# A change to a kernel

A Trainium2 kernel in Tile for eight cores. Each change is traced through the code before it is run; then its result is given, and at the end why.

## The inputs

From the reference program:

~~~python
kernel_name = 'mk_sandwich_d1_jaxref_r8_5f4898'
~~~

The reference program's inputs, by name, type and shape, before any split over the cores:

~~~text
L0_attn_hidden_states: bfloat16 [8, 256, 256]
L0_attn_in_proj_w: bfloat16 [10304, 256]
L0_attn_conv_w: bfloat16 [6144, 4]
L0_attn_conv_b: bfloat16 [6144]
L0_attn_dt_bias: bfloat16 [64]
L0_attn_A_log: bfloat16 [64]
L0_attn_D: bfloat16 [64]
L0_attn_norm_w: bfloat16 [4096]
L0_attn_out_proj_w: bfloat16 [256, 4096]
L0_ffn_gate_w: bfloat16 [8, 256]
L0_ffn_expert_fc1: bfloat16 [8, 176, 256]
L0_ffn_expert_fc2: bfloat16 [8, 176, 256]
L0_ffn_expert_proj: bfloat16 [8, 256, 176]
L0_ffn_shared_fc1: bfloat16 [704, 256]
L0_ffn_shared_fc2: bfloat16 [704, 256]
L0_ffn_shared_proj: bfloat16 [256, 704]
L0_ffn_shared_gate_w: bfloat16 [1, 256]
~~~

## The kernel

This version passes the check below. Parts that the changes do not touch are left out, as marked.

~~~python
import concourse.bass as bass
import concourse.tile as tile
from concourse import mybir
from concourse.masks import make_identity
from concourse.kernels.custom_comms.mesh import (
    tile_mesh_allgather_device,
    tile_mesh_alltoall_device,
)
ACT = mybir.ActivationFunctionType
ALU = mybir.AluOpType
BF = mybir.dt.bfloat16
F32 = mybir.dt.float32
ALL = ("core_a", "core_b", "hbm")
GROUPS = [list(range(8))]
EPS = 1e-5
NB, L, HID = 8, 256, 256
H_LOC, P_HD = 8, 64
CH = H_LOC * P_HD
NPH = 4
BPP = NB // NPH
F_E, F_S = 176, 88
NCH = 17
# ... lines 23 to 36 left out
def bc(ap, axis, n):
    a = ap.unsqueeze(axis)
    shape = list(a.shape)
    shape[axis] = n
    return a.to_broadcast(shape)
class Kernel:
# ... lines 43 to 46 left out
    def loads(self):
        nc, i, c = self.nc, self.i, self.cp
        pid = nc.partition_id()
        x = i["hidden_states"]
        self.xin = [c.tile([128, 4, HID], BF, name=f"xin{p}") for p in range(NPH)]
        def load_x(p, eng):
            eng.dma_start(
                out=self.xin[p][:],
                in_=x[BPP * p : BPP * (p + 1)].rearrange("b (j p) c -> p (b j) c", p=128),
            )
        load_x(0, nc.sync)
        w, cw, cb = i["in_proj_w"], i["conv_w"], i["conv_b"]
# ... lines 59 to 91 stand in the diff
        for n, key in enumerate(("dt_bias", "A_log", "D")):
            nc.scalar.dma_start(out=self.small[:, n, :], in_=i[key][:].partition_broadcast(128))
        self.wo_nat = c.tile([128, 2, CH], BF, name="wo_nat")
        nc.sync.dma_start(
# ... lines 96 to 98 left out
        nc.scalar.dma_start(out=self.nw_in[:], in_=i["norm_w"][:].rearrange("(a p) -> p a", p=128))
        self.fcn = c.tile([88, 2, 3, HID], BF, name="fcn")
        for w_, (e, s) in enumerate((("expert_fc1", "shared_fc1"), ("expert_fc2", "shared_fc2"))):
            nc.sync.dma_start(
# ... lines 103 to 109 stand in the diff
        )
        nc.sync.dma_start(out=self.prn[:, 1408:2112], in_=i["shared_proj"][:, :])
# ... lines 112 to 136 stand in the diff
        nc.gpsimd.memset(self.tri[:], 1.0)
        nc.gpsimd.affine_select(
            out=self.tri[:], in_=self.tri[:], compare_op=ALU.is_ge, fill=0.0,
            base=0, pattern=[[1, 128]], channel_multiplier=-1,
        )
        self.negm = c.tile([128, 128], BF, name="negm")
        nc.gpsimd.memset(self.negm[:], 0.0)
        nc.gpsimd.affine_select(
            out=self.negm[:], in_=self.negm[:], compare_op=ALU.is_ge, fill=-1e30,
            base=0, pattern=[[-1, 128]], channel_multiplier=1,
        )
        self.id4 = c.tile([128, 4, 128], BF, name="id4")
        nc.gpsimd.tensor_copy(out=self.id4[:], in_=bc(self.ident[:], 1, 4))
        self.ones32 = c.tile([128, 128], F32, name="ones32")
        nc.gpsimd.memset(self.ones32[:], 1.0)
        self.onesb = c.tile([128, 32], BF, name="onesb")
# ... lines 153 to 166 stand in the diff
        nc.gpsimd.memset(self.sel[:], 1.0)
        e = self.sel[:, 0:1408]
        nc.gpsimd.affine_select(
            out=e, in_=e, compare_op=ALU.is_ge, fill=0.0, base=0,
            pattern=[[1, 1408]], channel_multiplier=-F_E,
        )
        nc.gpsimd.affine_select(
            out=e, in_=e, compare_op=ALU.is_gt, fill=0.0, base=F_E,
            pattern=[[-1, 1408]], channel_multiplier=F_E,
        )
        s = self.sel[:, 1408:2112]
        nc.gpsimd.affine_select(
            out=s, in_=s, compare_op=ALU.is_ge, fill=0.0, base=-8,
            pattern=[[0, 704]], channel_multiplier=1,
        )
    def small_consts(self):
# ... lines 183 to 190 left out
        nc.vector.tensor_scalar_mul(out=dh[:], in0=self.small[:, 2, :], scalar1=0.5)
        self.DI = c.tile([128, 8, 128], BF, name="DI")
        nc.gpsimd.tensor_tensor(
            out=self.DI[:], in0=bc(self.ident[:], 1, 8), in1=bc(dh[:], 2, 128), op=ALU.mult
# ... lines 195 to 221 stand in the diff
        for k in range(2):
            nc.tensor.transpose(
# ... lines 224 to 238 stand in the diff
        ps = self.ps.tile([128, 4, HID], BF, name="g", bufs=2)
        for ct in range(4):
            for a in range(2):
                nc.tensor.transpose(
                    out=ps[:, ct, a * 128 : (a + 1) * 128],
                    in_=self.wo_nat[:, a, ct * 128 : (ct + 1) * 128], identity=self.ident[:],
                )
        for ct in range(4):
# ... lines 247 to 250 left out
    def ffn_weights(self):
        tc, nc, c = self.tc, self.nc, self.cp
        mE = c.tile([128, 4, F_E], BF, name="mE")
        mS = c.tile([128, 4, F_S], BF, name="mS")
# ... lines 255 to 266 left out
        mP = c.tile([128, NCH, 32], BF, name="mP")
        ps = self.ps.tile([128, NCH, 32], BF, name="g", bufs=2)
# ... lines 269 to 277 left out
        ps = self.ps.tile([128, 2, 10], BF, name="g", bufs=2)
        for k in range(2):
            nc.tensor.transpose(
                out=ps[:, k, 0:9], in_=self.gnat[:, k * 128 : (k + 1) * 128], identity=self.ident[0:9, 0:9]
            )
        nc.vector.tensor_copy(out=self.gT[:], in_=ps[:, :, 0:9])
# ... lines 284 to 300 stand in the diff
        mv = w.tile([128, 4, 2], F32, name="mv", bufs=2)
        rs = w.tile([128, 4], F32, name="rs", bufs=2)
        hn = w.tile([128, 4, HID], BF, name="hn", bufs=2)
        xin = self.xin[p]
        for t in range(4):
            nc.vector.bn_stats(out=st[:, t, :], in_=xin[:, t, :])
# ... lines 307 to 325 stand in the diff
        nc = self.nc
# ... lines 327 to 374 stand in the diff
        nc, c = self.nc, self.cp
        nt = NPH * 2 * BPP
        ps = self.ps.tile([128, nt, 8], F32, name="y", bufs=2)
        for p in range(NPH):
            for jt in range(2):
                for b in range(BPP):
                    t = (p * 2 + jt) * BPP + b
# ... lines 382 to 388 stand in the diff
        v = c.tile(sh, F32, name="dt_v")
        nc.vector.tensor_tensor(out=v[:], in0=ps[:], in1=bc(self.dtb[:], 1, nt), op=ALU.add)
        na = c.tile(sh, F32, name="dt_na")
        nc.vector.scalar_tensor_tensor(out=na[:], in0=v[:], scalar=-1.0, in1=v[:], op0=ALU.mult, op1=ALU.min)
# ... lines 393 to 395 left out
        nc.scalar.activation(out=l[:], in_=e[:], func=ACT.Ln, bias=1.0)
        dt = c.tile(sh, F32, name="dt")
        nc.vector.scalar_tensor_tensor(out=dt[:], in0=v[:], scalar=0.0, in1=l[:], op0=ALU.max, op1=ALU.add)
        self.dA = c.tile(sh, F32, name="dA")
        nc.vector.tensor_tensor(out=self.dA[:], in0=dt[:], in1=bc(self.negA[:], 1, nt), op=ALU.mult)
        self.dth = c.tile(sh, F32, name="dth")
# ... lines 402 to 429 stand in the diff
            pt = self.ps.tile([128, 3, 2, 128], BF, name="g", bufs=2)
            for kind in range(3):
# ... lines 432 to 438 stand in the diff
    def mix(self, p):
        nc, w, P = self.nc, self.work, self.P[p]
        bcT, xs = P["bcT"], P["xs"]
        CB = P["CB"] = w.tile([128, BPP, 3, 128], BF, name="cb", bufs=2)
        for b in range(BPP):
            ps = self.ps.tile([128, 3, 128], F32, name="g", bufs=2)
            nc.tensor.matmul(
                out=ps[:, 0:2, :], lhsT=bcT[:, 0, b, 0:128], rhs=bcT[:, 1, b, :], start=True, stop=True
            )
            nc.tensor.matmul(
                out=ps[:, 2, :], lhsT=bcT[:, 0, b, 128:256], rhs=bcT[:, 1, b, 128:256], start=True, stop=True
            )
            nc.scalar.mul(out=CB[:, b], in_=ps[:], mul=0.25)
            yield
        xdt = P["xdt"] = w.tile([128, 2, BPP, CH], BF, name="xdt", bufs=2)
        for jt in range(2):
            for b in range(BPP):
                nc.gpsimd.tensor_tensor(
                    out=xdt[:, jt, b, :].rearrange("p (h e) -> p h e", h=8),
                    in0=xs[:, jt, b, :].rearrange("p (h e) -> p h e", h=8),
                    in1=bc(self.dth[:, (p * 2 + jt) * BPP + b, :], 2, P_HD), op=ALU.mult,
                )
        yield
    def stage_b(self, p):
        nc, w, P = self.nc, self.work, self.P[p]
        RLT, CB, xs, xdt, sz = P["RLT"], P["CB"], P["xs"], P["xdt"], P["sz"]
        M1, M0 = [], {}
        d = [self.ps.tile([128, BPP, 2, 128], F32, name="d", bufs=4) for _ in range(4)]
        for b in range(BPP):
            for s in range(2):
                for q in range(4):
                    r = slice(32 * q, 32 * q + 9)
                    nc.tensor.matmul(
# ... lines 472 to 479 stand in the diff
            m = w.tile([128, BPP, 2, 128], BF, name="M1", bufs=4)
            nc.vector.tensor_tensor(out=m[:], in0=e[:], in1=bc(CB[:, :, 2, :], 2, 2), op=ALU.mult)
            M1.append(m)
        yield
        y2 = w.tile([128, 4, BPP, L], BF, name="y2", bufs=1)
        yg = w.tile([128, 4, BPP, L], BF, name="yg", bufs=1)
        def decays(b):
            M0[b] = []
            d = [self.ps.tile([128, 2, L], F32, name="d", bufs=4) for _ in range(4)]
            for s in range(2):
                for q in range(4):
                    r = slice(32 * q, 32 * q + 9)
                    nc.tensor.matmul(
# ... lines 493 to 502 stand in the diff
                m = w.tile([128, 2, L], BF, name="M0", bufs=8)
                nc.vector.tensor_tensor(
                    out=m[:], in0=e[:], in1=bc(CB[:, b, 0:2, :].rearrange("p j i -> p (j i)"), 1, 2), op=ALU.mult
                )
                M0[b].append(m)
        def outputs(b, cp):
            yp = self.ps.tile([128, 2, L], F32, name="y", bufs=2)
            for cc in range(2):
                ct = 2 * cp + cc
# ... lines 512 to 538 left out
        for c in range(3):
# ... lines 540 to 549 left out
            dst = pay[:, :, c].rearrange("p r b t -> p b r t")
            src = ps[:].rearrange("p b (r t) -> p b r t", t=32)
            if c == 0:
                nc.vector.tensor_copy(out=dst, in_=src)
            else:
                nc.scalar.copy(out=dst, in_=src)
            yield
        rx = P["rx"] = self.work.tile([128, 8, 3 * BPP * 32], BF, name="rx", bufs=3)
# ... lines 558 to 568 stand in the diff
                    o = ps[tp, c * 128 : (c + 1) * 128] if c < 2 else ps[tp, 256:257]
                    nc.tensor.matmul(
                        out=o, lhsT=v[:, s, c, :], rhs=self.ident[:] if c < 2 else self.meancol[:],
# ... lines 572 to 649 stand in the diff
                        nc.tensor.matmul(
                            out=pp[0:n, a, :], lhsT=fcw(2 * which + k, (g0 + a) * 128, n), rhs=hT[:, k, :],
                            start=(k == 0), stop=(k == 1),
                        )
            for a in range(ng):
                nc.tensor.matmul(
# ... lines 656 to 665 stand in the diff
            nc.vector.scalar_tensor_tensor(
                out=u[o], in0=th[o], scalar=1.0, in1=p1[o], op0=ALU.add, op1=ALU.mult
            )
# ... lines 669 to 675 stand in the diff
            nc.tensor.matmul(
# ... lines 677 to 700 stand in the diff
        with tc.tile_pool(name="const", bufs=1) as self.cp, tc.tile_pool(name="work", bufs=2) as self.work, \
# ... lines 702 to 754 stand in the diff
~~~

## The check

Each version is built for the chip and then run in the instruction-level simulator with its race detector on. The run must end, and the outputs must be finite and agree with the reference within bounds. A version can fail by a data race, a semaphore race, a deadlock, NaN or inf, wrong values, a read of memory that it has not written, or a refusal by the build. The simulator fills memory that was never written with NaN and refuses most reads of bytes that still belong to an earlier tile. Tile gives a tile its slot at its first write; tiles of one tag take their slots in the order in which the code first writes them, while other ready work may be reordered; a deadlock over slots is found when the kernel is built.

## Change 1, to the kernel above

~~~diff
--- before.py
+++ after.py
@@ -59,33 +59,32 @@
         self.wnat = c.tile([128, 10, HID], BF, name="wnat")
         self.wdt_nat = c.tile([8, HID], BF, name="wdt_nat")
         self.cw = c.tile([128, 6, 4], BF, name="cw")
-        self.cbr = c.tile([1, 6 * 128], BF, name="cbr")
+        self.cbn = c.tile([128, 2], BF, name="cbn")
+        nc.scalar.dma_start(
+            out=self.wnat[:, 8:10, :],
+            in_=w[8192:10240, :].rearrange("(n r) c -> r n c", n=2)[bass.ds(pid * 128, 128)],
+        )
+        nc.sync.dma_start(
+            out=self.wnat[:, 0:4, :],
+            in_=w[bass.ds(4096 + pid * 512, 512), :].rearrange("(a p) c -> p a c", p=128),
+        )
         nc.scalar.dma_start(
             out=self.cw[:, 4:6, :],
             in_=cw[4096:6144, :].rearrange("(n r) k -> r n k", n=2)[bass.ds(pid * 128, 128)],
         )
-        nc.sync.dma_start(
-            out=self.wnat[:, 8:10, :],
-            in_=w[8192:10240, :].rearrange("(n r) c -> r n c", n=2)[bass.ds(pid * 128, 128)],
+        nc.scalar.dma_start(
+            out=self.cbn[:], in_=cb[4096:6144].rearrange("(n r) -> r n", n=2)[bass.ds(pid * 128, 128)],
         )
         nc.scalar.dma_start(
             out=self.cw[:, 0:4, :],
             in_=cw[bass.ds(pid * 512, 512), :].rearrange("(a p) k -> p a k", p=128),
         )
-        nc.sync.dma_start(
-            out=self.wnat[:, 0:4, :],
-            in_=w[bass.ds(4096 + pid * 512, 512), :].rearrange("(a p) c -> p a c", p=128),
-        )
-        nc.scalar.dma_start(
-            out=self.cbr[:, 512:768].rearrange("o (n r) -> o n r", n=2),
-            in_=cb[4096:6144].rearrange("(n r) -> n r", n=2)[:, bass.ds(pid * 128, 128)].unsqueeze(0),
-        )
-        nc.scalar.dma_start(out=self.cbr[:, 0:512], in_=cb[bass.ds(pid * 512, 512)].unsqueeze(0))
-        nc.sync.dma_start(out=self.wdt_nat[:], in_=w[bass.ds(10240 + pid * 8, 8), :])
+        nc.scalar.dma_start(out=self.brow[0:1, :], in_=cb[bass.ds(pid * 512, 512)].unsqueeze(0))
         nc.sync.dma_start(
             out=self.wnat[:, 4:8, :],
             in_=w[bass.ds(pid * 512, 512), :].rearrange("(a p) c -> p a c", p=128),
         )
+        nc.sync.dma_start(out=self.wdt_nat[:], in_=w[bass.ds(10240 + pid * 8, 8), :])
         for p in range(1, NPH):
             load_x(p, nc.sync)
         self.small = c.tile([128, 3, 8], BF, name="small_in")
@@ -103,7 +102,7 @@
                 out=self.fcn[:, w_, 0:2, :], in_=i[e][0].rearrange("(a p) c -> p a c", p=88)
             )
             nc.sync.dma_start(out=self.fcn[:, w_, 2, :], in_=i[s][:, :])
-        self.prn = c.tile([32, 2112], BF, name="prn")
+        self.prn = self.work.tile([32, 2112], BF, name="f_hh", bufs=1)
         nc.sync.dma_start(
             out=self.prn[:, 0:1408].rearrange("p (e f) -> p e f", e=8),
             in_=i["expert_proj"].rearrange("e c f -> c e f"),
@@ -112,25 +111,28 @@
         self.gnat = c.tile([9, HID], BF, name="gnat")
         nc.sync.dma_start(out=self.gnat[0:8, :], in_=i["gate_w"][:, :])
         nc.sync.dma_start(out=self.gnat[8:9, :], in_=i["shared_gate_w"][:, :])
-        self.xres = []
-        for h in range(2):
-            t = c.tile([128, HID], BF, name=f"xres{h}")
-            for bl in range(4):
-                nc.sync.dma_start(
-                    out=t[bl * 32 : (bl + 1) * 32, :],
-                    in_=x[4 * h + bl, bass.ds(pid * 32, 32), :],
-                )
-            self.xres.append(t)
+        self.xres = c.tile([64, NPH, HID], BF, name="xres")
+        xr = x.rearrange("(p n) l c -> n l p c", n=2)
+        for n in range(2):
+            nc.sync.dma_start(
+                out=self.xres[32 * n : 32 * n + 32], in_=xr[n][bass.ds(pid * 32, 32)],
+            )
     def consts(self):
         nc, c = self.nc, self.cp
         self.ident = c.tile([128, 128], BF, name="ident")
         make_identity(nc, self.ident[:])
         self.mhalf = c.tile([128, 4], F32, name="mhalf")
         nc.vector.memset(self.mhalf[:], -0.5)
-        self.onesr = c.tile([1, 512], BF, name="onesr")
-        nc.vector.memset(self.onesr[:], 1.0)
-        self.hnT = c.tile([128, 2, NB, 3 + L], BF, name="hnT")
-        nc.vector.memset(self.hnT[:, :, :, 0:3], 0.0)
+        self.hnT = c.tile([128, 2, NB, L], BF, name="hnT")
+        self.xraw = c.tile([128, 4, BPP, 3 + L], BF, name="xraw")
+        nc.vector.memset(self.xraw[:, :, :, 0:3], 0.0)
+        self.bcraw = c.tile([128, 2, BPP, 3 + L], BF, name="bcraw")
+        nc.vector.memset(self.bcraw[:, :, :, 0:3], 0.0)
+        self.brow = c.tile([128, CH], BF, name="brow")
+        nc.vector.memset(self.brow[:], 0.0)
+        self.orow = c.tile([128, 128], BF, name="orow")
+        nc.vector.memset(self.orow[:], 0.0)
+        nc.vector.memset(self.orow[0:1, :], 1.0)
     def consts2(self):
         nc, c = self.nc, self.cp
         self.tri = c.tile([128, 128], F32, name="tri")
@@ -153,14 +155,11 @@
         nc.gpsimd.memset(self.onesb[:], 1.0)
         self.meancol = c.tile([128, 1], BF, name="meancol")
         nc.gpsimd.memset(self.meancol[:], 1.0 / (32 * 4096))
-        self.RL = []
-        for n in range(2):
-            t = c.tile([128, 4, 3, 4, 32], BF, name=f"RL{n}")
-            nc.gpsimd.memset(t[:], 0.0)
-            nc.gpsimd.memset(t[:, :, 0, :, 6:9], 1.0)
-            nc.gpsimd.memset(t[:, :, 1, :, 0:3], 1.0)
-            nc.gpsimd.memset(t[:, :, 2, :, 3:6], 1.0)
-            self.RL.append(t)
+        self.RL = c.tile([128, 8, 3, 4, 32], BF, name="RL")
+        nc.gpsimd.memset(self.RL[:], 0.0)
+        nc.gpsimd.memset(self.RL[:, :, 0, :, 6:9], 1.0)
+        nc.gpsimd.memset(self.RL[:, :, 1, :, 0:3], 1.0)
+        nc.gpsimd.memset(self.RL[:, :, 2, :, 3:6], 1.0)
     def consts3(self):
         nc, c = self.nc, self.cp
         self.sel = c.tile([9, 2112], BF, name="sel")
@@ -195,27 +194,30 @@
         )
         self.nw = c.tile([128, 4], F32, name="nw")
         nc.vector.tensor_scalar_mul(out=self.nw[:], in0=self.nw_in[:], scalar1=0.5)
-    def conv_weights(self, chunks):
+    def wtrans(self, name, src, n, tag, eng):
+        nc = self.nc
+        t = self.cp.tile([128, 2, n * 128], BF, name=name)
+        ps = self.ps.tile([128, 2, n * 128], BF, name=tag, bufs=2)
+        for k in range(2):
+            for a in range(n):
+                nc.tensor.transpose(
+                    out=ps[:, k, a * 128 : (a + 1) * 128],
+                    in_=self.wnat[:, src + a, k * 128 : (k + 1) * 128], identity=self.ident[:],
+                )
+        eng(out=t[:], in_=ps[:])
+        return t
+    def conv_taps(self):
         nc, c = self.nc, self.cp
-        for a in chunks:
-            src = a if a < 4 else a + 4
-            dg = self.work.tile([128, 4, 128], BF, name="dg", bufs=3)
-            eng = nc.gpsimd if a in (1, 3) else nc.vector
-            eng.tensor_tensor(
-                out=dg[:], in0=bc(self.ident[:], 1, 4), in1=bc(self.cw[:, a, :], 2, 128), op=ALU.mult
-            )
-            for k in range(2):
-                ps = self.ps.tile([128, 4, 128], F32, name="d", bufs=4)
-                nc.tensor.matmul(
-                    out=ps[:], lhsT=self.wnat[:, src, k * 128 : (k + 1) * 128], rhs=dg[:],
-                    start=True, stop=True,
-                )
-                dst = self.wx[:, k, :, a * 128 : (a + 1) * 128] if a < 4 else self.wbc[:, a - 4, k]
-                if k == 0:
-                    nc.scalar.copy(out=dst, in_=ps[:])
-                else:
-                    nc.vector.tensor_copy(out=dst, in_=ps[:])
-    def zdt_weights(self):
+        self.cwf = c.tile([128, 2, 4], F32, name="cwf")
+        nc.vector.tensor_copy(out=self.cwf[:], in_=self.cw[:, 4:6, :])
+        self.cbf = c.tile([128, 2], F32, name="cbf")
+        nc.vector.tensor_copy(out=self.cbf[:], in_=self.cbn[:])
+        self.dg = c.tile([128, 4, 4, 128], BF, name="dg")
+        for a in range(4):
+            (nc.gpsimd if a % 2 else nc.vector).tensor_tensor(
+                out=self.dg[:, a], in0=bc(self.ident[:], 1, 4), in1=bc(self.cw[:, a, :], 2, 128), op=ALU.mult
+            )
+    def dt_weights(self):
         nc, c = self.nc, self.cp
         self.wdt = c.tile([128, 2, 8], BF, name="wdt")
         ps = self.ps.tile([128, 2, 8], BF, name="y", bufs=2)
@@ -224,15 +226,6 @@
                 out=ps[:, k, :], in_=self.wdt_nat[:, k * 128 : (k + 1) * 128], identity=self.ident[0:8, 0:8]
             )
         nc.vector.tensor_copy(out=self.wdt[:], in_=ps[:])
-        self.wz = c.tile([128, 2, CH], BF, name="wz")
-        ps = self.ps.tile([128, 2, CH], BF, name="y", bufs=2)
-        for k in range(2):
-            for a in range(4):
-                nc.tensor.transpose(
-                    out=ps[:, k, a * 128 : (a + 1) * 128],
-                    in_=self.wnat[:, 4 + a, k * 128 : (k + 1) * 128], identity=self.ident[:],
-                )
-        nc.scalar.copy(out=self.wz[:], in_=ps[:])
     def out_weights(self):
         nc, c = self.nc, self.cp
         self.wo = c.tile([128, 4, HID], BF, name="wo")
@@ -284,17 +277,25 @@
         self.fE = c.tile([128, 4, 8, F_E], BF, name="fE")
         self.fS = c.tile([128, 4, 8, F_S], BF, name="fS")
         self.pr = c.tile([128, 8, NCH * 32], BF, name="pr")
-        tile_mesh_allgather_device(tc, self.fE[:], mE[:], "R p w f -> S p w R f", replica_groups=GROUPS)
-        tile_mesh_allgather_device(tc, self.fS[:], mS[:], "R p w f -> S p w R f", replica_groups=GROUPS)
-        tile_mesh_allgather_device(
-            tc, self.pr[:], mP[:].rearrange("p a c -> p (a c)"), "R p f -> S p R f", replica_groups=GROUPS
-        )
+        with tc.collective(
+            replica_groups=GROUPS, shared_outs=[self.fE[:], self.fS[:], self.pr[:]], sems=1
+        ) as cc:
+            (recv,) = cc.sems
+            n = 0
+            for dst, src, pat in (
+                (self.fE, mE[:], "R p w f -> S p w R f"),
+                (self.fS, mS[:], "R p w f -> S p w R f"),
+                (self.pr, mP[:].rearrange("p a c -> p (a c)"), "R p f -> S p R f"),
+            ):
+                cc.remote_dma_broadcast_einops(dst[:], src, remote_sem=recv, repeat=pat)
+                n += 16
+            cc.wait_inc(recv, n, acquire=[self.fE[:], self.fS[:], self.pr[:]])
     def rstd(self, out, var):
         nc = self.nc
         n = out.shape[1]
-        t = self.work.tile([128, n], F32, name=f"rstd{n}", bufs=4)
+        t = self.work.tile([out.shape[0], n], F32, name=f"rstd{n}", bufs=4)
         nc.vector.tensor_scalar_add(out=t[:], in0=var, scalar1=EPS)
-        nc.gpsimd.tensor_tensor(out=out, in0=t[:], in1=self.mhalf[:, 0:n], op=ALU.pow)
+        nc.gpsimd.tensor_tensor(out=out, in0=t[:], in1=self.mhalf[0 : out.shape[0], 0:n], op=ALU.pow)
     def ln_in(self, p):
         nc, w = self.nc, self.work
         st = w.tile([128, 4, 6], F32, name="st", bufs=2)
@@ -307,19 +308,29 @@
         for t in range(4):
             nc.vector.bn_aggr(out=mv[:, t, :], in_=st[:, t, :])
         self.rstd(rs[:], mv[:, :, 1])
-        for t in range(4):
-            nc.vector.tensor_scalar(
-                out=hn[:, t, :], in0=xin[:, t, :], scalar1=mv[:, t, 0:1], scalar2=rs[:, t : t + 1],
-                op0=ALU.subtract, op1=ALU.mult,
-            )
+        if p == 0:
+            for t in range(4):
+                nc.vector.tensor_scalar(
+                    out=hn[:, t, :], in0=xin[:, t, :], scalar1=mv[:, t, 0:1], scalar2=rs[:, t : t + 1],
+                    op0=ALU.subtract, op1=ALU.mult,
+                )
+        else:
+            nb = w.tile([128, 4], F32, name="nb", bufs=2)
+            nc.vector.scalar_tensor_tensor(
+                out=nb[:], in0=mv[:, :, 0], scalar=-1.0, in1=rs[:], op0=ALU.mult, op1=ALU.mult
+            )
+            for t in range(4):
+                nc.scalar.activation(
+                    out=hn[:, t, :], in_=xin[:, t, :], func=ACT.Identity, scale=rs[:, t : t + 1], bias=nb[:, t : t + 1]
+                )
         ps = self.ps.tile([128, 2, 4, 128], BF, name="y", bufs=2)
         for k in range(2):
             for t in range(4):
                 nc.tensor.transpose(
                     out=ps[:, k, t, :], in_=hn[:, t, k * 128 : (k + 1) * 128], identity=self.ident[:]
                 )
-        nc.vector.tensor_copy(
-            out=self.hnT[:, :, BPP * p : BPP * (p + 1), 3 : 3 + L],
+        (nc.vector.tensor_copy if p < 2 else nc.scalar.copy)(
+            out=self.hnT[:, :, BPP * p : BPP * (p + 1), :],
             in_=ps[:].rearrange("p k (b j) i -> p k b (j i)", b=BPP),
         )
     def silu2(self, out, ps):
@@ -327,48 +338,65 @@
         th = self.work.tile(list(ps.shape), F32, name="th", bufs=3)
         nc.scalar.activation(out=th[:], in_=ps, func=ACT.Tanh, scale=0.5)
         nc.vector.scalar_tensor_tensor(out=out, in0=th[:], scalar=1.0, in1=ps, op0=ALU.add, op1=ALU.mult)
-    def stage_a(self, p):
-        nc, w, P = self.nc, self.work, self.P[p]
-        b0 = BPP * p
-        hT = self.hnT
-        bcT = P["bcT"] = w.tile([128, 2, BPP, L], BF, name="bcT", bufs=2)
-        xs = P["xs"] = w.tile([128, 2, BPP, CH], BF, name="xs", bufs=2)
-        sz = P["sz"] = w.tile([128, 4, BPP, L], BF, name="sz", bufs=2)
+    def gtile(self, p, shape):
+        if p == 0:
+            return self.ps.tile(shape, F32, name="d", bufs=4)
+        return self.ps.tile(shape, F32, name="g", bufs=2)
+    def project(self, p, w, lo):
+        ps = self.gtile(p, [128, BPP, L])
+        for k in range(2):
+            self.nc.tensor.matmul(
+                out=ps[:], lhsT=w[:, k, lo : lo + 128], rhs=self.hnT[:, k, BPP * p : BPP * (p + 1), :],
+                start=(k == 0), stop=(k == 1),
+            )
+        return ps
+    def stage_bc(self, p):
+        nc, w = self.nc, self.work
+        bcT = self.P[p]["bcT"] = w.tile([128, 2, BPP, L], BF, name="bcT", bufs=2)
+        raw = self.bcraw
         for n in range(2):
-            ps = self.ps.tile([128, BPP, L], F32, name="g", bufs=2)
-            nc.tensor.matmul(
-                out=ps[:], lhsT=self.cbr[:, 512 + n * 128 : 640 + n * 128],
-                rhs=self.onesr[:].rearrange("p (b t) -> p b t", b=BPP), start=True, stop=False,
-            )
-            for tap in range(4):
-                for k in range(2):
-                    nc.tensor.matmul(
-                        out=ps[:], lhsT=self.wbc[:, n, k, tap, :], rhs=hT[:, k, b0 : b0 + BPP, tap : tap + L],
-                        start=False, stop=(tap == 3 and k == 1),
-                    )
-            self.silu2(bcT[:, n], ps[:])
+            ps = self.project(p, self.wbc, n * 128)
+            nc.scalar.copy(out=raw[:, n, :, 3 : 3 + L], in_=ps[:])
+            acc = w.tile([128, BPP, L], F32, name="ca", bufs=2)
+            nc.gpsimd.tensor_scalar(
+                out=acc[:], in0=raw[:, n, :, 3 : 3 + L], scalar1=self.cwf[:, n, 3:4], scalar2=self.cbf[:, n : n + 1],
+                op0=ALU.mult, op1=ALU.add,
+            )
+            for tap in range(3):
+                pr = w.tile([128, BPP, L], F32, name="cm", bufs=1)
+                nc.gpsimd.tensor_scalar(
+                    out=pr[:], in0=raw[:, n, :, tap : tap + L], scalar1=self.cwf[:, n, tap : tap + 1], scalar2=None,
+                    op0=ALU.mult,
+                )
+                nc.gpsimd.tensor_tensor(out=acc[:], in0=acc[:], in1=pr[:], op=ALU.add)
+            self.silu2(bcT[:, n], acc[:])
             yield
-        for jt in range(2):
-            for b in range(BPP):
-                ps = self.ps.tile([128, CH], F32, name="g", bufs=2)
+    def stage_x(self, p):
+        nc, w = self.nc, self.work
+        xs = self.P[p]["xs"] = w.tile([128, 2, BPP, CH], BF, name="xs", bufs=2)
+        raw = self.xraw
+        for ct in range(4):
+            ps = self.project(p, self.wx, ct * 128)
+            (nc.vector.tensor_copy if ct % 2 else nc.scalar.copy)(out=raw[:, ct, :, 3 : 3 + L], in_=ps[:])
+            yield
+        for b in range(BPP):
+            for jt in range(2):
+                ps = self.gtile(p, [128, 4, 128])
                 nc.tensor.matmul(
-                    out=ps[:], lhsT=self.onesr[:, 0:128], rhs=self.cbr[:, 0:512], start=True, stop=False
-                )
-                for tap in range(4):
-                    for k in range(2):
+                    out=ps[:].rearrange("p a c -> p (a c)"), lhsT=self.orow[:], rhs=self.brow[:], start=True, stop=False
+                )
+                for ct in range(4):
+                    for tap in range(4):
                         nc.tensor.matmul(
-                            out=ps[:], lhsT=hT[:, k, b0 + b, jt * 128 + tap : jt * 128 + tap + 128],
-                            rhs=self.wx[:, k, tap, :], start=False, stop=(tap == 3 and k == 1),
+                            out=ps[:, ct], lhsT=raw[:, ct, b, jt * 128 + tap : jt * 128 + tap + 128],
+                            rhs=self.dg[:, ct, tap], start=False, stop=(ct == 3 and tap == 3),
                         )
-                self.silu2(xs[:, jt, b, :], ps[:])
+                self.silu2(xs[:, jt, b, :], ps[:].rearrange("p a c -> p (a c)"))
                 yield
+    def stage_z(self, p):
+        sz = self.P[p]["sz"] = self.work.tile([128, 4, BPP, L], BF, name="sz", bufs=2)
         for ct in range(4):
-            ps = self.ps.tile([128, BPP, L], F32, name="g", bufs=2)
-            for k in range(2):
-                nc.tensor.matmul(
-                    out=ps[:], lhsT=self.wz[:, k, ct * 128 : (ct + 1) * 128],
-                    rhs=hT[:, k, b0 : b0 + BPP, 3 : 3 + L], start=(k == 0), stop=(k == 1),
-                )
+            ps = self.project(p, self.wz, ct * 128)
             self.silu2(sz[:, ct], ps[:])
             yield
     def dt_all(self):
@@ -382,7 +410,7 @@
                     for k in range(2):
                         nc.tensor.matmul(
                             out=ps[:, t, :],
-                            lhsT=self.hnT[:, k, BPP * p + b, 3 + jt * 128 : 3 + jt * 128 + 128],
+                            lhsT=self.hnT[:, k, BPP * p + b, jt * 128 : jt * 128 + 128],
                             rhs=self.wdt[:, k, :], start=(k == 0), stop=(k == 1),
                         )
         sh = [128, nt, 8]
@@ -402,28 +430,28 @@
         nc.vector.tensor_scalar_mul(out=self.dth[:], in0=dt[:], scalar1=0.5)
     def decay(self, p):
         nc, w, P = self.nc, self.work, self.P[p]
-        nt = 2 * BPP
-        dA4 = self.dA[:, p * nt : (p + 1) * nt, :].rearrange("p (j b) h -> p j b h", j=2)
-        cs = self.ps.tile([128, 2, BPP, 8], F32, name="g", bufs=2)
-        nc.tensor.matmul(out=cs[:, 0], lhsT=self.tri[:], rhs=dA4[:, 0], start=True, stop=True)
-        nc.tensor.matmul(out=cs[:, 1], lhsT=self.tri[:], rhs=dA4[:, 1], start=True, stop=False)
-        nc.tensor.matmul(out=cs[:, 1], lhsT=self.ones32[:], rhs=dA4[:, 0], start=False, stop=True)
-        RL = self.RL[p % 2]
-        Rv = RL[:, :, 0, :, 0:6].rearrange("p t q (s n) -> p t q s n", s=2)
-        def part(n):
-            return Rv[:, :, :, :, n]
-        csv = cs[:].rearrange("p j b (q s) -> p (j b) q s", s=2)
-        r1 = w.tile([128, 4, 4, 2], F32, name="r1", bufs=2)
-        r2 = w.tile([128, 4, 4, 2], F32, name="r2", bufs=2)
-        nc.vector.tensor_copy(out=part(0), in_=csv)
-        nc.vector.tensor_tensor(out=r1[:], in0=csv, in1=part(0), op=ALU.subtract)
-        nc.vector.tensor_copy(out=part(1), in_=r1[:])
-        nc.vector.tensor_tensor(out=r2[:], in0=r1[:], in1=part(1), op=ALU.subtract)
-        nc.vector.tensor_copy(out=part(2), in_=r2[:])
-        for s in range(2):
-            nc.vector.tensor_scalar_mul(
-                out=RL[:, :, 1 + s, :, 6:9], in0=RL[:, :, 0, :, 3 * s : 3 * s + 3], scalar1=-1.0
-            )
+        RL = self.RL
+        if p % 2 == 0:
+            dA5 = self.dA[:, p * 4 : p * 4 + 8, :].rearrange("p (u j b) h -> p u j b h", u=2, j=2)
+            cs = self.ps.tile([128, 2, 2, BPP, 8], F32, name="g", bufs=2)
+            nc.tensor.matmul(out=cs[:, :, 0], lhsT=self.tri[:], rhs=dA5[:, :, 0], start=True, stop=True)
+            nc.tensor.matmul(out=cs[:, :, 1], lhsT=self.tri[:], rhs=dA5[:, :, 1], start=True, stop=False)
+            nc.tensor.matmul(out=cs[:, :, 1], lhsT=self.ones32[:], rhs=dA5[:, :, 0], start=False, stop=True)
+            Rv = RL[:, :, 0, :, 0:6].rearrange("p t q (s n) -> p t q s n", s=2)
+            def part(n):
+                return Rv[:, :, :, :, n]
+            csv = cs[:].rearrange("p u j b (q s) -> p (u j b) q s", s=2)
+            r1 = w.tile([128, 8, 4, 2], F32, name="r1", bufs=1)
+            r2 = w.tile([128, 8, 4, 2], F32, name="r2", bufs=1)
+            nc.vector.tensor_copy(out=part(0), in_=csv)
+            nc.vector.tensor_tensor(out=r1[:], in0=csv, in1=part(0), op=ALU.subtract)
+            nc.vector.tensor_copy(out=part(1), in_=r1[:])
+            nc.vector.tensor_tensor(out=r2[:], in0=r1[:], in1=part(1), op=ALU.subtract)
+            nc.vector.tensor_copy(out=part(2), in_=r2[:])
+            for s in range(2):
+                nc.vector.tensor_scalar_mul(
+                    out=RL[:, :, 1 + s, :, 6:9], in0=RL[:, :, 0, :, 3 * s : 3 * s + 3], scalar1=-1.0
+                )
         yield
         RLT = P["RLT"] = w.tile([128, BPP, 3, 2, 128], BF, name="RLT", bufs=2)
         for b in range(BPP):
@@ -432,7 +460,7 @@
                 for jt in range(2):
                     nc.tensor.transpose(
                         out=pt[:, kind, jt, :],
-                        in_=RL[:, jt * BPP + b, kind].rearrange("p q c -> p (q c)"), identity=self.ident[:],
+                        in_=RL[:, (p % 2) * 4 + jt * BPP + b, kind].rearrange("p q c -> p (q c)"), identity=self.ident[:],
                     )
             nc.vector.tensor_copy(out=RLT[:, b], in_=pt[:])
             yield
@@ -472,8 +500,13 @@
                         out=d[q][:, b, s, :], lhsT=RLT[r, b, 1 + s, 1, :], rhs=RLT[r, b, 0, 1, :],
                         start=(b == 0 and s == 0), stop=False,
                     )
-        for q in range(4):
-            nc.tensor.matmul(out=d[q][:], lhsT=self.negm[:], rhs=self.id4[:], start=False, stop=True)
+        for r in range(4):
+            for g in range(4):
+                k = slice(32 * g, 32 * g + 32)
+                nc.tensor.matmul(
+                    out=d[(g + r) % 4][:].rearrange("p b s i -> p (b s) i")[:, :, k],
+                    lhsT=self.negm[k, :], rhs=self.id4[k, :, k], start=False, stop=True,
+                )
         for q in range(4):
             e = w.tile([128, BPP, 2, 128], BF, name="E", bufs=4)
             nc.scalar.activation(out=e[:], in_=d[q][:], func=ACT.Exp)
@@ -493,10 +526,12 @@
                         out=d[q][:, s, :], lhsT=RLT[r, b, 1 + s, 0, :],
                         rhs=RLT[r, b, 0].rearrange("p j i -> p (j i)"), start=(s == 0), stop=False,
                     )
-            for q in range(4):
-                nc.tensor.matmul(
-                    out=d[q][:, :, 0:128], lhsT=self.negm[:], rhs=self.id4[:, 0:2], start=False, stop=True
-                )
+            for r in range(4):
+                for g in range(4):
+                    k = slice(32 * g, 32 * g + 32)
+                    nc.tensor.matmul(
+                        out=d[(g + r) % 4][:, :, k], lhsT=self.negm[k, :], rhs=self.id4[k, 0:2, k], start=False, stop=True
+                    )
             for q in range(4):
                 e = w.tile([128, 2, L], BF, name="E", bufs=4)
                 nc.scalar.activation(out=e[:], in_=d[q][:], func=ACT.Exp)
@@ -558,11 +593,12 @@
         tile_mesh_alltoall_device(
             self.tc, rx[:], pay[:].rearrange("p r c b t -> p r (c b t)"), replica_groups=GROUPS
         )
-    def ffn(self, h):
+    def ffn(self, phases):
         nc, w = self.nc, self.work
-        ps = self.ps.tile([128, HID + 1], F32, name="y", bufs=2)
-        for n in range(2):
-            v = self.P[2 * h + n]["rx"][:].rearrange("p s (c t) -> p s c t", c=3)
+        T = 64 * len(phases)
+        ps = self.ps.tile([T, HID + 1], F32, name="y", bufs=2)
+        for n, p in enumerate(phases):
+            v = self.P[p]["rx"][:].rearrange("p s (c t) -> p s c t", c=3)
             tp = slice(64 * n, 64 * n + 64)
             for c in range(3):
                 for s in range(8):
@@ -572,78 +608,82 @@
                         start=(s == 0), stop=(s == 7),
                     )
             yield
-        st = w.tile([128, 6], F32, name="f_st", bufs=2)
-        mv = w.tile([128, 2], F32, name="f_mv", bufs=2)
-        ve = w.tile([128, 1], F32, name="f_ve", bufs=2)
+        st = w.tile([T, 6], F32, name="f_st", bufs=2)
+        mv = w.tile([T, 2], F32, name="f_mv", bufs=2)
+        ve = w.tile([T, 1], F32, name="f_ve", bufs=2)
         nc.vector.tensor_scalar(
             out=ve[:], in0=ps[:, 256:257], scalar1=EPS, scalar2=EPS, op0=ALU.add, op1=ALU.mult
         )
         nc.vector.bn_stats(out=st[:], in_=ps[:, 0:HID])
         nc.vector.bn_aggr(out=mv[:], in_=st[:])
         nc.vector.tensor_tensor(out=ve[:], in0=ve[:], in1=mv[:, 1:2], op=ALU.add)
-        ra = w.tile([128, 1], F32, name="f_ra", bufs=2)
-        nc.gpsimd.tensor_tensor(out=ra[:], in0=ve[:], in1=self.mhalf[:, 0:1], op=ALU.pow)
-        x1 = w.tile([128, HID], F32, name="x1", bufs=2)
+        ra = w.tile([T, 1], F32, name="f_ra", bufs=2)
+        nc.gpsimd.tensor_tensor(out=ra[:], in0=ve[:], in1=self.mhalf[0:T, 0:1], op=ALU.pow)
+        x1 = w.tile([T, HID], F32, name="x1", bufs=2)
         nc.vector.tensor_scalar(
             out=x1[:], in0=ps[:, 0:HID], scalar1=mv[:, 0:1], scalar2=ra[:], op0=ALU.subtract, op1=ALU.mult
         )
-        nc.vector.tensor_tensor(out=x1[:], in0=x1[:], in1=self.xres[h][:], op=ALU.add)
-        st2 = w.tile([128, 6], F32, name="f_st", bufs=2)
-        mv2 = w.tile([128, 2], F32, name="f_mv", bufs=2)
+        for n, p in enumerate(phases):
+            tp = slice(64 * n, 64 * n + 64)
+            nc.vector.tensor_tensor(out=x1[tp], in0=x1[tp], in1=self.xres[:, p], op=ALU.add)
+        st2 = w.tile([T, 6], F32, name="f_st", bufs=2)
+        mv2 = w.tile([T, 2], F32, name="f_mv", bufs=2)
         nc.vector.bn_stats(out=st2[:], in_=x1[:])
         nc.vector.bn_aggr(out=mv2[:], in_=st2[:])
-        r2 = w.tile([128, 1], F32, name="f_r2", bufs=2)
+        r2 = w.tile([T, 1], F32, name="f_r2", bufs=2)
         self.rstd(r2[:], mv2[:, 1:2])
-        hn = w.tile([128, HID], BF, name="f_hn", bufs=2)
+        hn = w.tile([T, HID], BF, name="f_hn", bufs=2)
         nc.vector.tensor_scalar(
             out=hn[:], in0=x1[:], scalar1=mv2[:, 0:1], scalar2=r2[:], op0=ALU.subtract, op1=ALU.mult
         )
-        pt = self.ps.tile([128, 2, 128], BF, name="g", bufs=2)
+        pt = self.ps.tile([128, 2, T], BF, name="g", bufs=2)
         for k in range(2):
-            nc.tensor.transpose(out=pt[:, k, :], in_=hn[:, k * 128 : (k + 1) * 128], identity=self.ident[:])
-        hT = w.tile([128, 2, 128], BF, name="f_hT", bufs=2)
+            nc.tensor.transpose(out=pt[:, k, :], in_=hn[:, k * 128 : (k + 1) * 128], identity=self.ident[0:T, 0:T])
+        hT = w.tile([128, 2, T], BF, name="f_hT", bufs=2)
         nc.vector.tensor_copy(out=hT[:], in_=pt[:])
         yield
-        pl = self.ps.tile([128, 9], F32, name="g", bufs=2)
+        pl = self.ps.tile([T, 9], F32, name="g", bufs=2)
         for k in range(2):
             nc.tensor.matmul(out=pl[:], lhsT=hT[:, k, :], rhs=self.gT[:, k, :], start=(k == 0), stop=(k == 1))
-        lg = w.tile([128, 9], F32, name="f_lg", bufs=2)
+        lg = w.tile([T, 9], F32, name="f_lg", bufs=2)
         nc.vector.tensor_copy(out=lg[:], in_=pl[:])
-        top = w.tile([128, 8], F32, name="f_top", bufs=2)
+        top = w.tile([T, 8], F32, name="f_top", bufs=2)
         nc.vector.max(out=top[:], in_=lg[:, 0:8])
-        nmx = w.tile([128, 1], F32, name="f_nmx", bufs=2)
+        nmx = w.tile([T, 1], F32, name="f_nmx", bufs=2)
         nc.vector.tensor_scalar_mul(out=nmx[:], in0=top[:, 0:1], scalar1=-1.0)
-        pe = w.tile([128, 9], F32, name="f_pe", bufs=2)
-        sm = w.tile([128, 1], F32, name="f_sm", bufs=2)
+        pe = w.tile([T, 9], F32, name="f_pe", bufs=2)
+        sm = w.tile([T, 1], F32, name="f_sm", bufs=2)
         nc.scalar.activation(out=pe[:, 0:8], in_=lg[:, 0:8], func=ACT.Exp, bias=nmx[:], accum_out=sm[:])
         nc.scalar.activation(out=pe[:, 8:9], in_=lg[:, 8:9], func=ACT.Exp, scale=-1.0)
-        rc = w.tile([128, 2], F32, name="f_rc", bufs=2)
+        rc = w.tile([T, 2], F32, name="f_rc", bufs=2)
         nc.vector.tensor_copy(out=rc[:, 0:1], in_=sm[:])
         nc.vector.tensor_scalar_add(out=rc[:, 1:2], in0=pe[:, 8:9], scalar1=1.0)
         nc.vector.reciprocal(out=rc[:], in_=rc[:])
-        cm = w.tile([128, 9], BF, name="f_cm", bufs=2)
-        keep = w.tile([128, 8], F32, name="f_keep", bufs=2)
+        cm = w.tile([T, 9], BF, name="f_cm", bufs=2)
+        keep = w.tile([T, 8], F32, name="f_keep", bufs=2)
         nc.vector.tensor_scalar(
             out=keep[:], in0=lg[:, 0:8], scalar1=top[:, 1:2], scalar2=rc[:, 0:1], op0=ALU.is_ge, op1=ALU.mult
         )
         nc.vector.tensor_tensor(out=cm[:, 0:8], in0=keep[:], in1=pe[:, 0:8], op=ALU.mult)
         nc.vector.tensor_copy(out=cm[:, 8:9], in_=rc[:, 1:2])
-        pc = self.ps.tile([9, 128], BF, name="g", bufs=2)
-        nc.tensor.transpose(out=pc[:], in_=cm[:], identity=self.ident[:])
-        cT = w.tile([9, 128], BF, name="f_cT", bufs=2)
+        pc = self.ps.tile([9, T], BF, name="g", bufs=2)
+        nc.tensor.transpose(out=pc[:], in_=cm[:], identity=self.ident[0:T, 0:T])
+        cT = w.tile([9, T], BF, name="f_cT", bufs=2)
         nc.vector.tensor_copy(out=cT[:], in_=pc[:])
         yield
-        hh = w.tile([128, NCH, 128], BF, name="f_hh", bufs=1)
+        hh = w.tile([128, NCH, T], BF, name="f_hh", bufs=1)
         def fcw(wk, f0, n):
             if f0 < 1408:
                 return self.fE[:, wk].rearrange("p r f -> p (r f)")[:, f0 : f0 + n]
             return self.fS[:, wk].rearrange("p r f -> p (r f)")[:, f0 - 1408 : f0 - 1408 + n]
-        for g0 in range(0, NCH, 4):
-            ng = min(4, NCH - g0)
+        G = 512 // T
+        for g0 in range(0, NCH, G):
+            ng = min(G, NCH - g0)
             n = min(128, 2112 - g0 * 128)
-            p1 = self.ps.tile([128, 4, 128], F32, name="d", bufs=4)
-            p2 = self.ps.tile([128, 4, 128], F32, name="d", bufs=4)
-            p3 = self.ps.tile([128, 4, 128], F32, name="g", bufs=2)
+            assert n == 128 or ng == 1
+            p1 = self.ps.tile([128, G, T], F32, name="d", bufs=4)
+            p2 = self.ps.tile([128, G, T], F32, name="d", bufs=4)
+            p3 = self.ps.tile([128, G, T], F32, name="g", bufs=2)
             for which, pp in ((0, p1), (1, p2)):
                 for a in range(ng):
                     for k in range(2):
@@ -656,10 +696,10 @@
                     out=p3[0:n, a, :], lhsT=self.sel[:, (g0 + a) * 128 : (g0 + a) * 128 + n], rhs=cT[:],
                     start=True, stop=True,
                 )
-            th = w.tile([128, 4, 128], F32, name="th", bufs=3)
-            u = w.tile([128, 4, 128], BF, name="f_u", bufs=2)
-            v = w.tile([128, 4, 128], BF, name="f_v", bufs=2)
-            cb = w.tile([128, 4, 128], BF, name="f_cb", bufs=2)
+            th = w.tile([128, G, T], F32, name="th", bufs=3)
+            u = w.tile([128, G, T], BF, name="f_u", bufs=2)
+            v = w.tile([128, G, T], BF, name="f_v", bufs=2)
+            cb = w.tile([128, G, T], BF, name="f_cb", bufs=2)
             o = (slice(0, n), slice(0, ng))
             nc.scalar.activation(out=th[o], in_=p1[o], func=ACT.Tanh, scale=0.5)
             nc.scalar.mul(out=cb[o], in_=p3[o], mul=0.5)
@@ -669,7 +709,7 @@
             nc.vector.tensor_tensor(out=v[o], in0=p2[o], in1=u[o], op=ALU.mult)
             nc.gpsimd.tensor_tensor(out=hh[0:n, g0 : g0 + ng], in0=v[o], in1=cb[o], op=ALU.mult)
             yield
-        po = self.ps.tile([128, HID], F32, name="y", bufs=2)
+        po = self.ps.tile([T, HID], F32, name="y", bufs=2)
         prv = self.pr[:].rearrange("p r (a c) -> p r a c", a=NCH)
         for a in range(NCH):
             n = min(128, 2112 - a * 128)
@@ -677,24 +717,24 @@
                 out=po[:].rearrange("p (r c) -> p r c", r=8), lhsT=hh[0:n, a, :], rhs=prv[0:n, :, a, :],
                 start=(a == 0), stop=(a == NCH - 1),
             )
-        st3 = w.tile([128, 6], F32, name="f_st", bufs=2)
-        mv3 = w.tile([128, 2], F32, name="f_mv", bufs=2)
+        st3 = w.tile([T, 6], F32, name="f_st", bufs=2)
+        mv3 = w.tile([T, 2], F32, name="f_mv", bufs=2)
         nc.vector.bn_stats(out=st3[:], in_=po[:])
         nc.vector.bn_aggr(out=mv3[:], in_=st3[:])
-        r3 = w.tile([128, 1], F32, name="f_r3", bufs=2)
+        r3 = w.tile([T, 1], F32, name="f_r3", bufs=2)
         self.rstd(r3[:], mv3[:, 1:2])
-        y = w.tile([128, HID], F32, name="f_y", bufs=1)
+        y = w.tile([T, HID], F32, name="f_y", bufs=1)
         nc.vector.tensor_scalar(
             out=y[:], in0=po[:], scalar1=mv3[:, 0:1], scalar2=r3[:], op0=ALU.subtract, op1=ALU.mult
         )
-        yo = self.cp.tile([128, HID], BF, name=f"yo{h}")
+        yo = w.tile([T, HID], BF, name="f_yo", bufs=2)
         nc.vector.tensor_tensor(out=yo[:], in0=y[:], in1=x1[:], op=ALU.add)
-        ev = self.work.tile([128, 8, HID], BF, name="every", bufs=1)
+        ev = self.work.tile([T, 8, HID], BF, name="every", bufs=1)
         tile_mesh_allgather_device(self.tc, ev[:], yo[:], "R p f -> S p R f", replica_groups=GROUPS)
-        for bl in range(4):
-            (nc.sync if bl % 2 == 0 else nc.scalar).dma_start(
-                out=self.out[4 * h + bl].rearrange("(r t) c -> t r c", t=32),
-                in_=ev[bl * 32 : (bl + 1) * 32],
+        for k in range(2 * len(phases)):
+            (nc.sync if k % 2 == 0 else nc.scalar).dma_start(
+                out=self.out[2 * phases[0] + k].rearrange("(r t) c -> t r c", t=32),
+                in_=ev[k * 32 : (k + 1) * 32],
             )
     def run(self):
         tc = self.tc
@@ -702,53 +742,65 @@
                 tc.tile_pool(name="ps", bufs=1, space=bass.MemoryType.PSUM) as self.ps, \
                 tc.manual_schedule(engines={mybir.EngineType.PE}):
             self.P = [{} for _ in range(NPH)]
+            self.consts()
             self.loads()
-            self.consts()
+            nc = self.nc
+            self.wbc = self.wtrans("wbc", 8, 2, "g", nc.scalar.copy)
+            self.wx = self.wtrans("wx", 0, 4, "y", nc.vector.tensor_copy)
             self.ln_in(0)
-            self.wx = self.cp.tile([128, 2, 4, CH], BF, name="wx")
-            self.wbc = self.cp.tile([128, 2, 2, 4, 128], BF, name="wbc")
-            self.conv_weights((4, 5))
-            A = self.stage_a(0)
-            next(A)
-            next(A)
-            self.conv_weights(range(4))
+            BC, X, Z = self.stage_bc(0), self.stage_x(0), self.stage_z(0)
+            self.conv_taps()
+            next(BC)
+            next(BC)
+            for _ in range(4):
+                next(X)
             self.consts2()
             self.small_consts()
-            self.zdt_weights()
-            self.ln_in(1)
-            next(A)
-            self.ln_in(2)
-            next(A)
-            self.ln_in(3)
-            next(A)
+            self.wz = self.wtrans("wz", 4, 4, "y", nc.scalar.copy)
+            self.dt_weights()
+            for n in range(4):
+                if n < 3:
+                    self.ln_in(n + 1)
+                next(X)
             self.dt_all()
-            next(A)
-            for _ in self.decay(0):
-                next(A)
-            for _ in self.mix(0):
-                next(A, None)
+            next(Z)
+            D = self.decay(0)
+            next(D)
+            next(Z)
+            next(Z)
+            for _ in D:
+                pass
+            next(Z)
+            for g in (Z, X, BC, self.mix(0)):
+                for _ in g:
+                    pass
             self.out_weights()
+            none = iter(())
             for p in range(NPH):
                 B = self.stage_b(p)
+                C = X = Z = D = M = F = none
                 if p + 1 < NPH:
-                    A, D, X = self.stage_a(p + 1), self.decay(p + 1), self.mix(p + 1)
-                    plan = "B A A B A X X A B D B D A A B D B A A B A A B B B X"
-                    if p == 0:
-                        self.consts3()
-                        plan = plan.replace("D B D", "D B W D")
-                else:
-                    A = self.ffn(0)
-                    D = X = iter(())
-                    plan = "B A A B A B A A B A B A B A B A B A B B B A"
+                    C, X, Z = self.stage_bc(p + 1), self.stage_x(p + 1), self.stage_z(p + 1)
+                    D, M = self.decay(p + 1), self.mix(p + 1)
+                plan = "B C C X B X X X B D X B Z X B Z D B Z D X B Z M M X B B B M"
+                if p == 0:
+                    self.consts3()
+                    plan = plan.replace("B Z M", "W B Z M")
+                if p == 2:
+                    F = self.ffn((0, 1))
+                    plan = "B C C X B F X X X B F D X B F Z X B F Z D B F Z D X B F Z M M F X B F B F B M F"
+                if p == 3:
+                    F = self.ffn((2,))
+                    plan = "B F B F B F B F B F B F B F B B B F"
                 for step in plan.split():
                     if step == "W":
                         self.ffn_weights()
                     else:
-                        next({"A": A, "B": B, "D": D, "X": X}[step], None)
-                for g in (A, D, X, B):
+                        next({"B": B, "C": C, "X": X, "Z": Z, "D": D, "M": M, "F": F}[step], None)
+                for g in (C, X, Z, D, M, B, F):
                     for _ in g:
                         pass
-            for _ in self.ffn(1):
+            for _ in self.ffn((3,)):
                 pass
 def kernel(tc: tile.TileContext, ins: dict, outs: list) -> None:
     Kernel(tc, ins, outs).run()
~~~

### Trace

1. The diff, hunk by hunk.
 - Loads: `cbr` goes; `cbn` [128,2] and `brow[0:1,:]` come. Queues are reordered. `prn` moves to work tag `f_hh`, one slot. `xres` becomes one [64,4,256] tile.
 - `consts`: `hnT` loses its pad; `xraw`, `bcraw`, `brow`, `orow` come. `RL` becomes one tile of eight columns.
 - `wtrans`, `conv_taps`, `dt_weights` replace the folded weights.
 - Three gathers become one collective with one semaphore. `rstd` follows its output's partitions.
 - `ln_in` uses ScalarE for p > 0. `stage_a` splits into `stage_bc`, `stage_x`, `stage_z`.
 - `decay` computes two phases at once. The mask matmuls in `stage_b` become 32-row pieces over the four `d` banks.
 - `ffn` takes a phase list, T = 128 or 64. `run` has new plans.

2. Initialisation. Is `brow` known when `loads` writes row 0? `self.consts()` now precedes `self.loads()`; it clears all 128 rows, then the DMA fills row 0. `orow` has row 0 at one, so the bias matmul adds `brow[0]` once. The pads `xraw[..., 0:3]` and `bcraw[..., 0:3]` are cleared, and the later copies write only `3 : 3 + L`. Tap 0 reads columns 0 to 255, tap 3 columns 3 to 258: inside 259.

3. Convolution order. `conv_taps` writes `cwf`, `cbf`, `dg` before the first `next(BC)`. The first four `next(X)` are projections; the next four are (b, jt) outputs. For ct=0, tap=0, lhsT is `raw[:, 0, b, jt*128 : +128]` and rhs a diagonal, giving time by channel, as `xs` needs. The bias matmul alone has `start=True` and covers the whole 2 KiB bank; later ones accumulate. GpSimd reads only `raw`, `cwf`, `acc`, `pr`, all SBUF. Reuse of `xraw` by phase p+1 is a tracked write after read.

4. Space. Removed: `wx` 6144, `wbc` 3072, `cbr` 1536, `onesr` 1024, `prn` 4224, old `dg` 3072, `hnT` 96 bytes. Added: `xraw` 4144, `bcraw` 2072, `dg` 4096, `ca` 4096, `cm` 2048, `brow` 1024, `xres` 1024, `orow` 256 and small tiles. The two sides nearly cancel. PSUM stays at d 4 + g 2 + y 2 = 8 banks; `wtrans` with n=4 takes 2*512*2 = 2048 bytes.

5. `prn` and `hh` share one slot. `prn` is consumed in `ffn_weights`, issued at the `W` step of p=0; "B Z M" occurs once in the plan. `hh` is first written in p=2. The slot is free by then.

6. `decay`. At p=0 the columns are dA 0..7, at p=2 8..15. Phase 1 transposes `RL` columns 4..7, from `(p % 2) * 4 + jt * BPP + b`. The second `start=True` clears flags only after the first product is complete, and the third matmul adds to the second's columns. Correct. Decay(2) overwrites `RL` after decay(1)'s transposes; the dependency is visible through the tile.

7. Collective. Three broadcasts raise `recv`; the wait is for 48. Could an early completion meet an intermediate threshold? There is only one wait, for the total, and it acquires all three outputs. Whether one broadcast gives each receiver exactly 16 is decided in library code not printed; no fault is asserted.

8. `ffn` shapes. T=128: G=4, g0 = 0,4,...,16, the last with n=64, ng=1. T=64: G=8, g0 = 0,8,16, the last again n=64, ng=1. The assertion holds. Output batches are 0..3, 4..5, 6..7. `rx` of phase 3 reuses phase 0's slot, read in p=2.

9. Residual add: `nc.vector.tensor_tensor(out=x1[tp], in0=x1[tp], in1=self.xres[:, p], ...)`. For phases (0,1), n=1: in0 starts at partition 64, in1 at 0, both SBUF. The Trainium skill (VectorE: DVE Perf Modes) says the compiler back end refuses a tensor_tensor whose SBUF inputs start at different partitions, and describes a hang with a later instruction. Tile however has a rule that makes the endangered later instructions wait, which means it accepts the form. So the hang is covered; a refusal remains possible, depending on whether this build runs that verifier.

10. Slots across plan steps. In p=2, F holds one `y` slot over two B steps; B's `y` tiles can use the other if slots come from the free pool. F's `p1`, `p2`, `p3` finish inside one step, as do the `d` tiles of `decays`. Parts of `stage_b` are left out, but no printed line closes a cycle.

11. Mask matmuls, values first. Formerly all 128 rows of `negm` met `id4`. Now g uses `negm[k, :]` and `id4[k, :, k]` with k = 32g..32g+31. A column i in k has its only identity one in row i of the same block, so 32 rows suffice. Over r, g each bank receives every g once. Values agree.

12. Mask matmuls, banks. Does each row tile keep its own bank? The preceding decay matmuls do: rows 32q to bank q. For the mask, r=0: g=0,1,2,3 go to d[0],d[1],d[2],d[3]. r=1: to d[1],d[2],d[3],d[0]. r=3: to d[3],d[0],d[1],d[2]. So rows 32..63 write d[1] in r=0, and three matmuls later rows 0..31 write d[1] in r=1. Each output covers all 128 partitions, hence all quadrants, in 128 fp32 columns (64 in `decays`).

13. Does anything order that pair? Both are on the PE; the engine is under `manual_schedule`, which fixes issue order, and no wait stands between them. The Trainium skill (PSUM) says two TensorE writes from different row tiles of one tiling mode into one bank and quadrant raise a collision, wrong sums or error 1004. Tile gives two TensorE instructions queue order only, stated to be insufficient across row tiles.

14. Does the rotation by r save it? Row group 0's r=1 matmul waits only for row group 0's r=0 matmul. Row group 1's r=0 matmul starts about 4 ns after that one, so it ends slightly later. The r=1, g=0 write to d[1] can thus meet the tail of the r=0, g=1 write. The rotation separates matmuls inside one round, not across rounds. Tensor completion is in program order, but that does not keep two row tiles from overlapping in a bank. The suspicion stays open and is the finding.

15. Weighing. The row-tile bank conflict occurs in the first `stage_b(0)` step and again in each `decays`. The mixed start partitions in `ffn` come as a build refusal, if at all, and Tile's own rule argues against that. Other places close. What keeps a pass possible is that the simulator may treat tensor program order as sufficient. The forecast is a PSUM bank conflict between unordered tensor writes.

Verdict before the run: it fails with a data race (chance of passing: 42 in 100).

### Result

The version failed with a data race.

~~~text
concourse.bass_interp.WorkerRaceCondition: Worker process crashed during simulation: 1 (exit code 1), 2 (exit code 1), 3 (exit code 1), 4 (exit code 1), 5 (exit code 1), 6 (exit code 1), 7 (exit code 1), 8 (exit code 1)
Worker 1 raised bass_rust.PsumBankConflict: PSUM bank conflict (core 0): PE WRITE(d_643) and the earlier PE WRITE(d_643) both use PSUM bank 5, partitions 0-31, and nothing orders them: the earlier instruction is PE instruction #435 and engine PE is only synchronized with PE instructions through #379. PSUM collision: two Tensor Engine matmuls from different row tiles (stationary operands at SBUF partitions 32 and 0, tiling mode 32x128) write the same PSUM bank quadrant (partitions 0-127 and 0-127) without ordering. The PE array runs different row tiles of one tiling mode concurrently; on trn2 t [cut]
Prior Instruction I-663 :  PE Matmult out=[dt.float32@d_643_set+32:[[512, 128], [128, 4], [1, 32]]] in=[dt.bfloat16@id4_289_set+16416:[[512, 32], [128, 4], [1, 32]], dt.bfloat16@negm_284_set+4096:[[128, 32], [1, 128]]] start_tensor_calc=False stop_tensor_calc=True tile_size=(32, 128) tile_position=(32, 0) ldweights=False  layer=timed_kernel
Current Instruction I-666 :  PE Matmult out=[dt.float32@d_643_set:[[512, 128], [128, 4], [1, 32]]] in=[dt.bfloat16@id4_289_set:[[512, 32], [128, 4], [1, 32]], dt.bfloat16@negm_284_set:[[128, 32], [1, 128]]] start_tensor_calc=False stop_tensor_calc=True tile_size=(32, 128) tile_position=(0, 0) ldweights=False  layer=timed_kernel
Prior Instruction Traceback:
File "kernel.py", line 806, in kernel
Kernel(tc, ins, outs).run()
File "kernel.py", line 799, in run
next({"B": B, "C": C, "X": X, "Z": Z, "D": D, "M": M, "F": F}[step], None)
File "kernel.py", line 506, in stage_b
nc.tensor.matmul(
Cur
~~~

## Trying a fix

Steps 12 to 14 found this. I-663 is r=0, g=1 (`negm`, row 32) and I-666 is r=1, g=0 (row 0); both write `d_643`, bank 5. The earlier is #435; PE is synchronized only through #379. `decays` repeats the pattern. The message is cut after "on trn2 t".

~~~diff
--- before.py
+++ after.py
@@ -501,11 +501,6 @@
                         start=(b == 0 and s == 0), stop=False,
                     )
-        for r in range(4):
-            for g in range(4):
-                k = slice(32 * g, 32 * g + 32)
-                nc.tensor.matmul(
-                    out=d[(g + r) % 4][:].rearrange("p b s i -> p (b s) i")[:, :, k],
-                    lhsT=self.negm[k, :], rhs=self.id4[k, :, k], start=False, stop=True,
-                )
+        for q in range(4):
+            nc.tensor.matmul(out=d[q][:], lhsT=self.negm[:], rhs=self.id4[:], start=False, stop=True)
         for q in range(4):
             e = w.tile([128, BPP, 2, 128], BF, name="E", bufs=4)
@@ -527,10 +522,8 @@
                         rhs=RLT[r, b, 0].rearrange("p j i -> p (j i)"), start=(s == 0), stop=False,
                     )
-            for r in range(4):
-                for g in range(4):
-                    k = slice(32 * g, 32 * g + 32)
-                    nc.tensor.matmul(
-                        out=d[(g + r) % 4][:, :, k], lhsT=self.negm[k, :], rhs=self.id4[k, 0:2, k], start=False, stop=True
-                    )
+            for q in range(4):
+                nc.tensor.matmul(
+                    out=d[q][:, :, 0:128], lhsT=self.negm[:], rhs=self.id4[:, 0:2], start=False, stop=True
+                )
             for q in range(4):
                 e = w.tile([128, 2, L], BF, name="E", bufs=4)
~~~

One 128-row matmul per bank spans every row group, so no two row tiles of one tiling mode share a bank; the form after the row-32q decay matmuls is the one the starting version passed with. The mask values and the tile sizes stay. The run stopped in `stage_b`, so the single collective with its count of 48, the shared `f_hh` slot and the mixed start partitions in `ffn` may not have been exercised. The counts agree, which favours a pass. Chance of passing: 80 in 100.

The patched version passed the check.

The pass confirms that whole 128-row mask matmuls remove the bank conflict at both places, and that the collective, the `f_hh` slot and the mixed start partitions in `ffn` hold in the simulator; the patched version was not run on a chip. The patch cures the fault without a wait and gives up the 32-row split of the mask.

## Why change 1 failed

The rule that decides is in the message and, by name, in the Trainium skill (PSUM): different row tiles of one tiling mode may not write one bank and quadrant unordered, and queue order does not count. The page measured error 1004, or silently wrong sums at 1-2 columns, so such writes can go wrong on a chip too; this kernel was not run on one. Before change 1 one matmul over all 128 rows masked each bank.

The trace in hindsight. Steps 12 to 14 decided it: the row-tile and bank table, then the missing wait; step 14 even names the reported pair.
Step 3 is false at "GpSimd reads only `raw`, `cwf`, `acc`, `pr`": in `stage_bc` it also reads `cbf` as `scalar2`, and in `conv_taps` it reads `ident` and `cw`. All of these are in SBUF too, so its conclusion stands.
The mixed start partitions of step 9 are untouched by the patch; the patched version passed, so this build does not refuse them. The chip stays open there. Step 7 rested on unprinted library code, step 10 on left-out lines; the pass bears both out.

To carry over. When matmuls use row tiles of the array, as when one over 128 rows is cut into 32-row pieces, tabulate row tile against PSUM bank and 32-partition quadrant over the whole loop: within one tiling mode each bank and quadrant should receive one row tile only, unless a wait or an explicit drain separates the writes, because TensorE issue order does not.
